# A change to a kernel

A Trainium2 kernel in raw Bass. Each change is traced through the code before it is run; then its result is given, and at the end why.

## The inputs

From the reference program:

~~~python
kernel_name = 'mk_audio_tower_d1_tok_audfeat1024_r4_3d906a'
~~~

The reference program's inputs, by name, type and shape:

~~~text
x: float32 [32, 750, 256]
L0_tok_W1: float32 [256, 256, 12]
L0_tok_b1: float32 [256]
L0_tok_W2: float32 [256, 256, 12]
L0_tok_b2: float32 [256]
L0_tok_gamma: float32 [256]
L0_tok_beta: float32 [256]
L0_tok_adpfactor: float32 []
L0_attn_Wq: float32 [256, 256]
L0_attn_bq: float32 [256]
L0_attn_Wk: float32 [256, 256]
L0_attn_bk: float32 [256]
L0_attn_Wv: float32 [256, 256]
L0_attn_bv: float32 [256]
L0_attn_Wo: float32 [256, 256]
L0_attn_bo: float32 [256]
L0_attn_m: float32 [16]
L0_ffn_w_gate: float32 [768, 256]
L0_ffn_w_up: float32 [768, 256]
L0_ffn_w_down: float32 [256, 768]
~~~

## The kernel

This version passes the check below. Parts that the changes do not touch are left out, as marked.

~~~python
import math
from contextlib import ExitStack
import concourse.bass as bass
from concourse import mybir
F32, F32R = mybir.dt.float32, mybir.dt.float32r
I16, U16, I32 = mybir.dt.int16, mybir.dt.uint16, mybir.dt.int32
ACT = mybir.ActivationFunctionType
ALU = mybir.AluOpType
RMAX = bass.bass_isa.ReduceOp.max
AXX, XY = mybir.AxisListType.X, mybir.AxisListType.XY
PASSES = ((0, 0), (0, 1), (1, 0))
B, L, D, KC = 32, 750, 256, 12
PAD = (KC - 2) // 2
N = (L + 2 * PAD - KC) // 2 + 1
CH = D // 128
J = KC // 2
TAPS = 3
GRP = J // TAPS
NW = 2 * CH * GRP
UT = 128
ROWS = 384
KINDS = 3
NPAIR = B // 2
NCT = NPAIR * KINDS
XL = 2 * UT + J
SL = UT + 2
OFF = (PAD + 1) // 2, PAD // 2
T, TOK = 3, N // 3
HEADS, HD = 16, 16
LN_EPS = 1e-5
SURE = 0.3
STREAMS = ((0, 2, ALU.subtract, SL), (1, 3, ALU.subtract, SL - 1), (1, 2, ALU.add, UT),
           (2, 1, ALU.subtract, UT), (4, 5, ALU.add, UT), (5, 4, ALU.subtract, UT))
NS = len(STREAMS)
USES = ((0, 0), (2, 0), (3, 0), (1, 0)), ((1, 1), (4, 0), (5, 0), (0, 2))
NI = 768
BLK = 32
NTOK = B * N
FT = 500
NFT = NTOK // FT
HT = NI // 128
QMAX = 32767.0
def wait(eng, sem, count):
    if not isinstance(count, int) or count > 0:
        eng.wait_ge(sem, count)
def wait_alone(eng, sem, count, seen):
    if not isinstance(count, int) or count > 0:
        eng.wait_ge(sem, count)
        eng.sem_inc(seen, 1)
class Arena:
    def __init__(self, nc, start):
        self.nc, self.at = nc, start
    def cut(self, name, shape, dt=F32):
        tile = self.nc.alloc_sbuf_tensor_at(name, shape, dt, offset=self.at)
        size = math.prod(shape[1:]) * (2 if dt == I16 else 4)
        self.at += (size + 31) // 32 * 32
        return tile[:]
def arenas(nc, ctx, name, size, count):
    start = (nc.sbuf_base + 31) // 32 * 32
    ctx.enter_context(nc.sbuf_tensor(name, [128, size // 4], F32))
    return [Arena(nc, start) for _ in range(count)]
def conv_rows(dram, n, k):
    rows = dram["hx"].rearrange("s p e k d -> (s p e) k d").rearrange("(b n) k d -> b n k d", n=ROWS)
    return rows[bass.ds(n, 1), 0:N, k].rearrange("b (t p) d -> p (b t) d", p=TOK)
class AttentionPrep:
    def __init__(self, nc, ctx, a, dram, cuts):
        def sem(name):
            return ctx.enter_context(nc.semaphore(name))
        self.a, self.dram = a, dram
        self.qkv_w_raw = cuts.cut("qkv_w_raw", [128, CH, 3 * D])
        self.qkv_w = [cuts.cut(f"qkv_w{p}", [128, CH, 3 * D], F32R) for p in range(2)]
        self.wo, self.bias_qkv = cuts.cut("wo", [128, CH, D]), cuts.cut("bias_qkv", [128, 3 * D])
        self.m_rep, self.m_exp, self.n_base, self.inv_scaling = (
            cuts.cut(x, [128, CH]) for x in ("m_rep", "m_exp", "n_base", "inv_scaling"))
        self.neg_half, self.eps = cuts.cut("a_neg_half", [128, T]), cuts.cut("a_eps", [128, T])
        self.ident, self.block_ones = cuts.cut("ident", [128, 128]), cuts.cut("block_ones", [128, 128])
        self.head_mask = cuts.cut("head_mask", [128, CH, 128])
        self.xn = cuts.cut("xn", [TOK, 2, T, D])
        self.consts_in, self.xn_in = sem("a_consts_in"), [sem(f"xn_in{i}") for i in range(2)]
        self.arena_free, self.set, self.built, self.m_steps = sem("arena_free"), sem("a_set"), sem("a_built"), sem("m_steps")
        self.qkv_w_hi, self.qkv_w_lo = sem("qkv_w_hi"), sem("qkv_w_lo")
    def load(self, sp):
        sp.sem_inc(self.arena_free, 1)
        for i, name in enumerate(("WqT", "WkT", "WvT")):
            sp.dma_start(self.qkv_w_raw[:, :, i * D:(i + 1) * D], self.a[name]).then_inc(self.consts_in, 16)
        sp.dma_start(self.m_rep, self.a["m_rep"]).then_inc(self.consts_in, 16)
        sp.dma_start(self.wo, self.a["WoT"]).then_inc(self.consts_in, 16)
        for i, name in enumerate(("bq", "bk", "bv")):
            sp.dma_start(self.bias_qkv[:, i * D:(i + 1) * D],
                         self.a[name].rearrange("(o n) -> o n", o=1).broadcast_to([128, D])).then_inc(self.consts_in, 16)
        for n in range(2):
            sp.dma_start(self.xn[:, n], conv_rows(self.dram, n, 1)).then_inc(self.xn_in[n], 16)
    def scalar(self, act):
        act.wait_ge(self.consts_in, 16 * 8)
        act.activation(self.m_exp, self.m_rep, ACT.Sigmoid).then_inc(self.m_steps, 1)
        act.activation(self.qkv_w[0], self.qkv_w_raw, ACT.Copy).then_inc(self.qkv_w_hi, 1)
    def vector(self, dve):
        dve.wait_ge(self.qkv_w_hi, 1)
        dve.tensor_tensor(self.qkv_w[1], self.qkv_w_raw, self.qkv_w[0].bitcast(F32), ALU.subtract).then_inc(self.qkv_w_lo, 1)
    def gpsimd(self, pool):
        pool.wait_ge(self.arena_free, 1)
        for tile, value in ((self.ident, 0.0), (self.block_ones, 1.0), (self.neg_half, -0.5), (self.eps, LN_EPS),
                            (self.n_base, float(N))):
            pool.memset(tile, value).then_inc(self.set, 1)
        pool.wait_ge(self.set, 5)
        pool.affine_select(out=self.ident, in_=self.ident, compare_op=ALU.not_equal, fill=1.0, base=0,
                           pattern=[[-1, 128]], channel_multiplier=1).then_inc(self.built, 1)
        heads = self.block_ones.rearrange("p (j r) -> p j r", r=HD)
        pool.affine_select(out=heads, in_=heads, compare_op=ALU.is_ge, fill=0.0, base=0,
                           pattern=[[-HD, 128 // HD], [0, HD]], channel_multiplier=1).then_inc(self.built, 1)
        pool.wait_ge(self.built, 2)
        pool.affine_select(out=heads, in_=heads, compare_op=ALU.is_ge, fill=0.0, base=HD - 1,
                           pattern=[[HD, 128 // HD], [0, HD]], channel_multiplier=-1).then_inc(self.built, 1)
        pool.wait_ge(self.m_steps, 1)
        pool.tensor_scalar(self.m_exp, self.m_exp, -1.0, None, ALU.mult).then_inc(self.m_steps, 1)
        pool.wait_ge(self.m_steps, 2)
        pool.tensor_tensor(self.inv_scaling, self.n_base, self.m_exp, ALU.pow).then_inc(self.m_steps, 1)
        pool.wait_ge(self.m_steps, 3)
        pool.wait_ge(self.built, 3)
        for c in range(CH):
            pool.tensor_scalar(self.head_mask[:, c], self.block_ones, self.inv_scaling[:, c:c + 1], None, ALU.mult
                               ).then_inc(self.m_steps, 1)
class WeightQuantiser:
    def __init__(self, nc, ctx, a, cuts):
        def sem(name):
            return ctx.enter_context(nc.semaphore(name))
        self.a = a
        self.mats = ("w_gate", NI // 128, D), ("w_up", NI // 128, D), ("w_down", D // 128, NI)
        self.raw = [cuts.cut(f"{n}_raw", [128, r, i]) for n, r, i in self.mats]
        self.scale = [cuts.cut(f"{n}_scale", [128, r * i // BLK]) for n, r, i in self.mats]
        self.inv = [cuts.cut(f"{n}_inv", [128, r * i // BLK]) for n, r, i in self.mats]
        self.wq = [cuts.cut(f"{n}_q", [128, r, i], I16) for n, r, i in self.mats]
        self.raw_in = [sem(f"{n}_in") for n, *_ in self.mats]
        self.amax, self.scaled, self.divided, self.rounded, self.done = (
            sem(f"w_{x}") for x in ("amax", "scaled", "divided", "rounded", "dequantised"))
    def load(self, sp):
        for i, (name, _r, _i) in enumerate(self.mats):
            sp.dma_start(self.raw[i], self.a[name].rearrange("(r p) i -> p r i", p=128)).then_inc(self.raw_in[i], 16)
    def blocks(self, i, tile):
        return tile.rearrange("p r (b e) -> p (r b) e", e=BLK)
    def by_block(self, i, tile):
        _n, r, cols = self.mats[i]
        return tile[:, :, None].broadcast_to([128, r * cols // BLK, BLK])
    def vector(self, dve, s):
        if s < 3:
            dve.wait_ge(self.raw_in[s], 16)
            dve.tensor_reduce(self.scale[s], self.blocks(s, self.raw[s]), AXX, ALU.max, apply_absolute_value=True
                              ).then_inc(self.amax, 1)
            dve.wait_ge(self.amax, 2 * s + 1)
            dve.tensor_scalar(self.scale[s], self.scale[s], 1.0 / 7.0, 1e-12, ALU.mult, ALU.max).then_inc(self.amax, 1)
            dve.wait_ge(self.amax, 2 * s + 2)
            dve.reciprocal(self.inv[s], self.scale[s]).then_inc(self.scaled, 1)
        if 3 <= s < 6:
            i = s - 3
            dve.wait_ge(self.rounded, i + 1)
            dve.tensor_tensor(self.blocks(i, self.raw[i]), self.blocks(i, self.wq[i]), self.by_block(i, self.scale[i]),
                              ALU.mult).then_inc(self.done, 1)
        if 2 <= s < 5:
            i = s - 2
            dve.wait_ge(self.divided, i + 1)
            dve.tensor_scalar(self.wq[i], self.raw[i], 7.0, -8.0, ALU.min, ALU.max).then_inc(self.rounded, 1)
    def gpsimd(self, pool, s):
        if 1 <= s < 4:
            i = s - 1
            pool.wait_ge(self.scaled, i + 1)
            pool.tensor_tensor(self.blocks(i, self.raw[i]), self.blocks(i, self.raw[i]), self.by_block(i, self.inv[i]),
                               ALU.mult).then_inc(self.divided, 1)
def conv_tower(nc, a, dram, seen, arena, prep):
    ctx = ExitStack()
    def sb(name, shape, dt=F32):
        return ctx.enter_context(nc.sbuf_tensor(name, shape, dt))
    used = []
    def sem(name):
        used.append(ctx.enter_context(nc.semaphore(name)))
        return used[-1]
    RING = 3
    with ctx:
        conv_w = [arena.cut(f"conv_w{p}", [128, NW, 4, 2 * D], F32R) for p in range(2)]
        x_raw = [sb(f"x_raw{i}", [128, 2 * CH, XL]) for i in range(KINDS)]
        stream = sb("stream", [128, 2 * CH, NS, SL])
        s_part = [[sb(f"s_part{p}_{buf}", [128, 2, NS, SL], F32R)[:] for buf in range(RING - 1)] for p in range(2)]
        last_parts, w_buffers = arenas(nc, ctx, "last_parts", 2 * 2 * NS * SL * 4, 2)
        for p in range(2):
            s_part[p].append(last_parts.cut(f"s_part{p}_{RING - 1}", [128, 2, NS, SL], F32R))
        bias12 = sb("bias12", [128, 2 * D])
        gamma, beta, bias_o = sb("gamma", [128, D]), sb("beta", [128, D]), sb("bias_o", [128, D])
        adp = sb("adp", [128, 1])
        neg_half, eps = sb("neg_half", [128, 2]), sb("eps", [128, 2])
        y = sb("y", [128, 2, 2 * D])
        z, gate = y[:, :, 0:D], y[:, :, D:2 * D]
        hx = sb("hx", [128, 2, 2, 2, D])
        stats = [sb(f"c_stats{i}", [128, 2, 6]) for i in range(2)]
        mv = [sb(f"c_mv{i}", [128, 2, 2]) for i in range(2)]
        var_eps = [sb(f"c_var_eps{i}", [128, 2]) for i in range(2)]
        rstd = [sb(f"c_rstd{i}", [128, 2]) for i in range(2)]
        bank = [ctx.enter_context(nc.psum_tensor(f"conv_bank{i}", [128, 512], F32)) for i in range(8)]
        w_raw = [w_buffers.cut(f"w_raw{b}", [128, TAPS, 2 * D]) for b in range(2)]
        w_sum = hx[:].rearrange("p b e k d -> p (b e k d)").rearrange("p (k d) -> p k d", k=4)[:, 0:3]
        consts_in, ones_set = sem("c_consts_in"), sem("c_ones_set")
        w_in = [sem(f"w_in{i}") for i in range(2)]
        w_sums, w_signs, w_hi, w_lo = sem("w_sums"), sem("w_signs"), sem("w_hi"), sem("w_lo")
        zeros_set, tails_set = sem("zeros_set"), sem("tails_set")
        x_in = [sem(f"x_in{i}") for i in range(KINDS)]
        stream_ready, s_hi, s_lo = sem("stream_ready"), sem("s_hi"), sem("s_lo")
        half_done, out_sum, gate_ready, gated = sem("half_done"), sem("out_sum"), sem("gate_ready"), sem("gated")
        stats_ready = [sem(f"c_stats_ready{i}") for i in range(2)]
        mv_ready = [sem(f"c_mv_ready{i}") for i in range(2)]
        veps_ready = [sem(f"c_veps_ready{i}") for i in range(2)]
        rstd_ready = [sem(f"c_rstd_ready{i}") for i in range(2)]
        z_norm, z_gamma, z_beta, sigz_ready = sem("z_norm"), sem("z_gamma"), sem("z_beta"), sem("sigz_ready")
        h_ready, xn_ready, h_bo_ready = sem("h_ready"), sem("c_xn_ready"), sem("h_bo_ready")
        hx_stored = [sem(f"hx_stored{i}") for i in range(2)]
        sp_seen, dve_seen = seen[:2]
        def steps(run, eng, lag):
            for s in range(2 * KINDS):
                run(s, s // KINDS, s, s > 0, s >= lag)
            with eng.Fori(2, NPAIR - 1, 2) as pair:
                for k in range(2 * KINDS):
                    run(pair * KINDS + k, pair + k // KINDS, k, True, True)
            for s in range(NCT, NCT + lag):
                run(s, None, s % (2 * KINDS), False, True)
# ... lines 222 to 231 left out
        FIRST = (0, 2)
        N_PIECES = [len(list(x_pieces(0, kind))) for kind in range(KINDS)]
        block = ctx.enter_context(nc.Block())
        @block.sync
        def _(sp):
# ... lines 237 to 263 left out
            for kind in range(KINDS):
                reload(1, kind)
            with sp.Fori(2, NPAIR - 1, 2) as pair:
                for k in range(2 * KINDS):
                    reload(pair + k // KINDS, k % KINDS)
# ... lines 269 to 300 left out
            def run(s, pair, k, start, end):
                f = s - 2
                if start:
                    high(s, k, 0)
                if end:
                    act.wait_ge(out_sum, 5 * f + 5)
                    act.activation(gate, gate, ACT.Sigmoid, scale=adp[:, 0:1]).then_inc(gate_ready, 1)
                if start:
                    high(s, k, 1)
                if end:
                    act.wait_ge(z_beta, f + 1)
                    act.activation(gate, z, ACT.Sigmoid).then_inc(sigz_ready, 1)
# ... lines 313 to 354 left out
            def run(s, pair, k, start, end):
                if start:
                    streams(s, pair, k, 0)
                if end:
                    finish(s - 3, (k - 3) % 2)
                if start:
                    streams(s, pair, k, 1)
# ... lines 362 to 422 left out
            def run(s, pair, k, start, end):
                if start:
                    low(s, k, 0)
                if end:
                    take(s - 2, k % 2)
                if start:
                    low(s, k, 1)
                if end:
                    finish(s - 2, k % 2)
# ... lines 432 to 434 left out
        def _(pe):
            def conv(s, k):
                m = bank[4 * (k % 2):4 * (k % 2) + 4]
                wait(pe, out_sum, 5 * (s - 1))
                for c in range(CH):
                    pe.wait_ge(s_lo, CH * s + c + 1)
                    for w in range(2 * GRP * c, 2 * GRP * (c + 1)):
                        if isinstance(s, int) and s == 0:
                            pe.wait_ge(w_lo, 4 * (w + 1))
                        ph, grp = w // GRP % 2, w % GRP
                        for f, (st, shift) in enumerate(USES[grp]):
                            for i, (a_, b_) in enumerate(PASSES):
                                mm = pe.matmul(m[f][:], s_part[a_][ring(k, c)][:, ph, st, shift:shift + UT],
                                               conv_w[b_][:, w, f], start=(w == 0 and i == 0),
                                               stop=(w == NW - 1 and i == 2))
                    mm.then_inc(half_done, 1)
            for s in range(2 * KINDS):
                conv(s, s)
            with pe.Fori(2, NPAIR - 1, 2) as pair:
                for k in range(2 * KINDS):
                    conv(pair * KINDS + k, k)
    return [s.num for s in used]
def attention(nc, a, dram, seen, x_max, prep, quant):
    ctx = ExitStack()
    def sb(name, shape, dt=F32):
        return ctx.enter_context(nc.sbuf_tensor(name, shape, dt))
    def sem(name):
        return ctx.enter_context(nc.semaphore(name))
    with ctx:
# ... lines 464 to 481 left out
        bank = [ctx.enter_context(nc.psum_tensor(f"att_bank{i}", [128, 512], F32)) for i in range(8)]
        XNT, QT = bank[0:2], bank[0:2]
        QK = bank[2], bank[4], bank[5]
        V01, V2, MWO, HEADM = bank[3], bank[6], bank[7], bank[5]
        XN3T = bank[2], bank[4]
        ATT = bank[3], bank[6]
# ... lines 488 to 500 left out
        sp_seen, dve_seen = seen[:2]
        def steps(run, eng, last=4):
            for s in range(6):
                run(s, s % 2, lambda k, s=s: s >= k)
            with eng.Fori(6, B - 1, 2) as i:
                for par in range(2):
                    run(i + par, par, lambda k: True)
# ... lines 508 to 513 left out
        def _(sp):
            quant.load(sp)
            def load(dst, n, k, sem_):
                sp.dma_start(dst, conv_rows(dram, n, k)).then_inc(sem_, 16)
            def run(s, par, has):
                if has(0) and not (isinstance(s, int) and s < 2):
                    wait_alone(sp, xnT_done, 2 * (s - 1), sp_seen)
                    load(xn[:, par], s, 1, xn_in[par])
                if has(2):
                    wait_alone(sp, h2_ready, 2 * (s - 3), sp_seen)
                    load(h_bo[:, par], s - 2, 0, h_in[par])
                if has(4):
                    m = s - 4
                    wait_alone(sp, h2_ready, 2 * m + 2, sp_seen)
                    sp.dma_start(dram["h2"][bass.ds(m, 1)].rearrange("b t p d -> p (b t) d"), h2[:, par]
                                 ).then_inc(h2_stored[par], 16)
                if has(5):
                    m, mp = s - 5, 1 - par
                    wait_alone(sp, xn3T_ready, 2 * m + 2, sp_seen)
                    sp.dma_start(dram["xn3T"][:, :, bass.ds(m * N, N)], xn3T[:, mp]).then_inc(xn3T_stored[mp], 16)
            steps(run, sp, 5)
            for par in range(2):
                sp.wait_ge(h2_stored[par], 8 * B)
                sp.wait_ge(xn3T_stored[par], 8 * B)
        @block.scalar
        def _(act):
            def run(s, par, has):
                if has(0):
                    wait(act, v_done, 3 * (s - 1))
                    for c in range(CH):
                        act.wait_ge(xnT_done, 2 * s + c + 1)
                        act.activation(xnT[0][par][:, c], XNT[c][:, 0:N], ACT.Copy).then_inc(xnT_hi, 1)
                if has(4):
                    m = s - 4
                    act.wait_ge(shift_ready, m + 1)
                    wait(act, xn3T_done, 2 * (m - 1))
                    for t in range(T):
                        act.activation(xn3[:, par, t], h2[:, par, t], ACT.Identity, scale=rstd[:, par, t:t + 1],
                                       bias=shift[:, par, t:t + 1]).then_inc(xn3_ready, 1)
                if has(1):
                    n, np_ = s - 1, 1 - par
                    wait(act, norm2_ready, 4 * n)
                    for t in range(T):
                        act.wait_ge(qk_ready, 3 * n + t + 1)
                        act.activation(qk_sq[:, t], qk[:, np_, t], ACT.Square).then_inc(sq_ready, 1)
                if has(3):
                    m = s - 3
                    act.wait_ge(mwo_done, m + 1)
                    wait(act, att_done, 2 * m)
                    act.activation(m_wo[:].rearrange("p c d -> p (c d)"), MWO[:], ACT.Copy).then_inc(mwo_ready, 1)
                if has(4):
                    m = s - 4
                    wait(act, xn3T_stored[par], stored(par, m))
                    wait(act, x_amax_ready, m - 1)
                    for c in range(CH):
                        act.wait_ge(xn3T_done, 2 * m + c + 1)
                        act.activation(xn3T[:, par, c], XN3T[c][:, 0:N], ACT.Copy).then_inc(xn3T_ready, 1)
                if has(1):
                    n = s - 1
                    act.wait_ge(norm2_ready, 4 * n + 4)
                    act.activation(nr[:], norm2[:], ACT.Sqrt).then_inc(root_ready, 1)
                if has(2):
                    n = s - 2
                    wait(act, att_done, 2 * (n - 1))
                    for c in range(CH):
                        act.wait_ge(qT_done, 2 * n + c + 1)
                        act.activation(qT[:, par, c], QT[c][:, 0:N], ACT.Copy).then_inc(qT_ready, 1)
            steps(run, act)
        @block.gpsimd
        def _(pool):
            def run(s, par, has):
                if has(1):
                    n, np_ = s - 1, 1 - par
                    pool.wait_ge(inv_ready, n + 1)
                    rows = qk[:, np_].rearrange("p t (h e) -> p (t h) e", e=HD)
                    pool.tensor_tensor(rows, rows, inv_norm[:, np_, :, None].broadcast_to([TOK, NH3, HD]), ALU.mult
                                       ).then_inc(qkn_ready, 1)
                if has(3):
                    m, mp = s - 3, 1 - par
                    pool.wait_ge(mv_ready, 3 * m + 3)
                    pool.tensor_tensor(var_eps[:], mv[:, :, 1], eps[0:TOK], ALU.add).then_inc(veps_ready, 1)
                    pool.wait_ge(veps_ready, m + 1)
                    wait(pool, xn3_ready, 3 * (m - 1))
                    pool.tensor_tensor(rstd[:, mp], var_eps[:], neg_half[0:TOK], ALU.pow).then_inc(rstd_ready, 1)
            def run_and_quantise(s, par, has):
                run(s, par, has)
                if isinstance(s, int):
                    quant.gpsimd(pool, s)
            steps(run_and_quantise, pool)
            pool.wait_ge(x_amax_ready, B + 1)
            pool.partition_all_reduce(x_max[:], x_amax1[:], 128, RMAX).then_inc(all_reduced, 1)
            pool.wait_ge(all_reduced, 1)
# ... lines 606 to 689 left out
            def qkv(n, par):
                pe.wait_ge(xnT_lo, 2 * n + 2)
                wait(pe, xn3T_ready, 2 * (n - 3))
                wait(pe, headm_ready, n - 1)
                def product(dst, t, lo, hi, done):
                    for c in range(CH):
                        for i, (a_, b_) in enumerate(PASSES):
                            mm = pe.matmul(dst, xnT[a_][par][:, c, t * TOK:(t + 1) * TOK], qkv_w[b_][:, c, lo:hi],
                                           start=(c == 0 and i == 0), stop=(c == CH - 1 and i == 2))
                    mm.then_inc(done, 1)
                for t in range(T):
                    product(QK[t][0:TOK], t, 0, 2 * D, qk_done)
                wait(pe, h2_ready, 2 * (n - 2))
                for t in range(T):
                    product(V2[0:TOK, 0:D] if t == 2 else V01[0:TOK, t * D:(t + 1) * D], t, 2 * D, 3 * D, v_done)
            def run(s, par, has):
                if has(0):
                    pe.wait_ge(xn_in[par], stored(par, s) + 16)
                    wait(pe, qT_ready, 2 * (s - 2))
                    if not has(3):
                        wait(pe, xnT_lo, 2 * s)
                    transposes(XNT, xn[:, par], xnT_done)
                if has(1):
                    if not has(4):
                        wait(pe, qk_ready, 3 * (s - 1))
                        wait(pe, v_ready, 2 * (s - 1))
                    qkv(s - 1, 1 - par)
                if has(3):
                    m, mp = s - 3, 1 - par
                    pe.wait_ge(headm_ready, m + 1)
                    wait(pe, mwo_ready, m)
                    for c in range(CH):
                        mm = pe.matmul(MWO[:, c * D:(c + 1) * D], head_m[:, mp, c], wo[:, c], start=True, stop=True)
                    mm.then_inc(mwo_done, 1)
                if has(4):
                    m = s - 4
                    pe.wait_ge(xn3_ready, 3 * m + 3)
                    if has(1):
                        pe.wait_ge(qk_ready, 3 * (s - 1) + 2)
                    transposes(XN3T, xn3[:, par], xn3T_done)
                if has(2):
                    n = s - 2
                    pe.wait_ge(qkn_ready, n + 1)
                    if has(0):
                        pe.wait_ge(xnT_lo, 2 * s + 2)
                    transposes(QT, qk[:, par], qT_done)
                    pe.wait_ge(v_ready, 2 * n + 2)
                    if has(1):
                        pe.wait_ge(qk_ready, 3 * (s - 1) + 3)
                    for c in range(CH):
                        f = slice(c * 128, (c + 1) * 128)
                        for t in range(T):
                            mm = pe.matmul(HEADM[:, f], v[:, par, t, f], qk[:, par, t, D + c * 128:D + (c + 1) * 128],
                                           start=(t == 0), stop=(t == T - 1))
                    mm.then_inc(headm_done, 1)
                if has(3):
                    m, mp = s - 3, 1 - par
                    pe.wait_ge(mwo_ready, m + 1)
                    pe.wait_ge(qT_ready, 2 * m + 2)
                    if has(1):
                        pe.wait_ge(v_ready, 2 * (s - 1) + 2)
                    for t in range(T):
                        dst = ATT[1][0:TOK, 0:D] if t == 2 else ATT[0][0:TOK, t * D:(t + 1) * D]
                        for c in range(CH):
                            mm = pe.matmul(dst, qT[:, mp, c, t * TOK:(t + 1) * TOK], m_wo[:, c],
                                           start=(c == 0), stop=(c == CH - 1))
                        if t:
                            mm.then_inc(att_done, 1)
            steps(run, pe)
class Chain:
    def __init__(self, eng, sem):
        self.eng, self.sem, self.n = eng, sem, 0
    def step(self, ins):
        self.n += 1
        ins.then_inc(self.sem, 1)
        self.eng.wait_ge(self.sem, self.n)
def ffn_weights(nc, dram, quant, ident, gu_w, down_w, x_rows, x_in, past_sems):
    groups = []
    for i in range(2):
        for k in range(CH):
            for r in range(0, HT, 3):
                groups.append((i, [(r + j, k) for j in range(3)],
                               lambda p, i=i, k=k, r=r: gu_w[p][:, k, i * NI + r * 128:i * NI + (r + 3) * 128]))
    for k in range(0, HT, 2):
        groups.append((2, [(r, k + j) for j in range(2) for r in range(CH)],
                       lambda p, k=k: down_w[p][:, k:k + 2].rearrange("q k d -> q (k d)")))
    with ExitStack() as ctx:
        def sem(name):
            return ctx.enter_context(nc.semaphore(name))
        bank = [ctx.enter_context(nc.psum_tensor(f"w_bank{i}", [128, 512], F32)) for i in range(8)]
        w_turned, w_hi, w_lo = (sem(x) for x in ("w_turned", "ffn_w_hi", "ffn_w_lo"))
        block = ctx.enter_context(nc.Block())
        @block.sync
        def _(sp):
            for n in range(ROWS_RING):
                sp.dma_start(x_rows[:, n], dram["xn3T"][:, :, n * FT:(n + 1) * FT]).then_inc(x_in[n], 16)
        @block.gpsimd
        def _(pool):
            pool.sem_clear(range(min(past_sems), max(past_sems) + 1))
        @block.tensor
        def _(pe):
            for g, (i, tiles, _put) in enumerate(groups):
                wait(pe, w_lo, g - 7)
                for n, (r, k) in enumerate(tiles):
                    tr = pe.transpose(bank[g % 8][:, n * 128:(n + 1) * 128], quant.raw[i][:, r, k * 128:(k + 1) * 128],
                                      ident)
                tr.then_inc(w_turned, 1)
        @block.scalar
        def _(act):
            for g, (_i, tiles, put) in enumerate(groups):
                act.wait_ge(w_turned, g + 1)
                act.activation(put(0), bank[g % 8][:, 0:128 * len(tiles)], ACT.Copy).then_inc(w_hi, 1)
        @block.vector
        def _(dve):
            for g, (_i, tiles, put) in enumerate(groups):
                dve.wait_ge(w_hi, g + 1)
                dve.tensor_tensor(put(1), bank[g % 8][:, 0:128 * len(tiles)], put(0).bitcast(F32), ALU.subtract
                                  ).then_inc(w_lo, 1)
SLOTS = 3
ROWS_RING = 4
G_RING = 3
LAG = 3
NB = 8
UNITS = 3 * NFT
KEPT = NFT - G_RING
class FfnBuffers:
    def __init__(self, nc, ctx, cuts_x):
        self.x_part = [cuts_x.cut(f"x_part{p}", [128, SLOTS, CH, FT], F32R) for p in range(2)]
        self.x_full = cuts_x.cut("x_full", [128, CH, FT])
        self.gi = cuts_x.cut("gi", [128, 2, HT, FT], I16)
        self.si = cuts_x.cut("si", [128, HT, FT], U16)
        self.g = ctx.enter_context(nc.sbuf_tensor("g", [128, G_RING, HT, FT], F32))
        self.gs = ctx.enter_context(nc.sbuf_tensor("gs", [128, 2, HT, FT], I16))
        ui_area = arenas(nc, ctx, "ui_area", 12288, 3)
        rows_area = arenas(nc, ctx, "rows_area", 18048, 4)
        self.ui = ui_area[0].cut("ui", [128, 2, HT, FT], I16)
        self.se_sig = ui_area[1].cut("se_sig", [128, HT, FT])
        self.h2_rows = ui_area[2].cut("h2_rows", [128, H2_RING, 2, D])
        self.x_rows = rows_area[0].cut("x_rows", [128, ROWS_RING, CH, FT])
        self.gs_rows = rows_area[1].cut("gs_rows", [128, G_RING, HT, FT], I16)
        self.se_part = [rows_area[2].cut(f"se_part{p}", [128, CH, FT], F32R) for p in range(2)]
        self.res = rows_area[3].cut("res", [128, RES_RING, 2, D])
def ffn_products(nc, dram, gu_w, x_int, x_max, sx, buf, x_in, s_3, s_u, o_top, o_far, o_in):
    with ExitStack() as ctx:
        def sb(name, shape, dt=F32):
            return ctx.enter_context(nc.sbuf_tensor(name, shape, dt))
        def sem(name):
            return ctx.enter_context(nc.semaphore(name))
        def one(name, dt=F32):
            return sb(name, [128, 1], dt)
        x_part, x_full, x_rows, g, gi, si = buf.x_part, buf.x_full, buf.x_rows, buf.g, buf.gi, buf.si
        gs, gs_rows, ui, o = buf.gs, buf.gs_rows, buf.ui, buf.g
        se_part, se_sig = buf.se_part, buf.se_sig
        inv_x, g_row, g_low, g_neg_row, g_pos, g_neg, g_top = (
            one(x) for x in ("inv_x", "g_row", "g_low", "g_neg_row", "g_pos", "g_neg", "g_top"))
        g_tmp, s_g, f_g, sig_top, p_pos, value, p_row, p_all, p_top, p_tmp, f_3 = (
            one(x) for x in ("g_tmp", "s_g", "f_g", "sig_top", "p_pos", "p_value", "p_row", "p_all", "p_top", "p_tmp", "f_3"))
        gi_top, si_top, search = one("gi_top", I16), one("si_top", U16), one("search", I32)
        u_row, u_top, u_tmp, f_u, o_row = (one(x) for x in ("u_row", "u_top", "u_tmp", "f_u", "o_row"))
        g_max, g_min, p_max, o_max = (sb(x, [128, NFT]) for x in ("g_max", "g_min", "p_max", "o_max"))
        u_max = sb("u_max", [128, NFT * HT // 2])
        pair = [ctx.enter_context(nc.psum_tensor(f"ffn_pair{i}", [128, 2, 512], F32)) for i in range(NB // 2)]
        x_scales, int_ready, part_hi, part_ready, done = (
            sem(x) for x in ("x_scales", "int_ready", "part_hi", "part_ready", "prod_done"))
        g_taken, low_seen, top_seen = sem("g_taken"), sem("low_seen"), sem("top_seen")
        row_low, row_ready, all_max, g_scales = sem("row_low"), sem("row_ready"), sem("all_max"), sem("g_scales")
        gi_top_ready, sig_top_ready = sem("gi_top_ready"), sem("sig_top_ready")
        p_row_ready, p_all_ready, p_scales = sem("p_row_ready"), sem("p_all_ready"), sem("p_scales")
        gi_ready, sig_ready, si_ready, gs_ready = sem("gi_ready"), sem("sig_ready"), sem("si_ready"), sem("gs_ready")
        u_taken, u_row_ready, u_all_ready, u_scales = (
            sem(x) for x in ("u_taken", "u_row_ready", "u_all_ready", "u_scales"))
        ui_taken, o_ready, o_max_ready, o_row_ready, o_all_ready = (
            sem(x) for x in ("ui_taken", "o_ready", "o_max_ready", "o_row_ready", "o_all_ready"))
        g_stored, g_in, gs_in, o_stored = ([sem(f"{x}{i}") for i in range(G_RING)]
                                           for x in ("g_stored", "g_in", "gs_in", "o_stored"))
        gs_stored = [sem(f"gs_stored{i}") for i in range(2)]
        se_hi, se_ready, se_done, se_taken, se_sig_ready, se_si_ready, se_p_ready, se_max_ready = (
            sem(f"se_{x}") for x in ("hi", "ready", "done", "taken", "sig_ready", "si_ready", "p_ready", "max_ready"))
        N_GATE, N_SEARCH = 5, 10
        def tokens(n):
            return slice(n * FT, (n + 1) * FT)
        def banks(m, i):
            return pair[(HT * m + 2 * i) % NB // 2][:, :, 0:FT]
        def rows(tile):
            return tile.rearrange("b q m t -> q (b m) t")
        def search_tiles(eng, run):
            eng.wait_ge(g_scales, N_SEARCH)
            once = eng.value_load(search[0:1, 0:1], min_val=0, max_val=1)
            with eng.If(once != 0):
                run(0)
                with eng.Fori(1, NFT - 1) as n:
                    run(n)
        block = ctx.enter_context(nc.Block())
        @block.sync
        def _(sp):
            for n in range(NFT):
                if n + ROWS_RING < NFT:
                    sp.wait_ge(int_ready, n + 1)
                    sp.dma_start(x_rows[:, n % ROWS_RING], dram["xn3T"][:, :, tokens(n + ROWS_RING)]
                                 ).then_inc(x_in[n % ROWS_RING], 16)
                sp.wait_ge(g_taken, HT * n + HT)
                sp.dma_start(rows(dram["g"][n:n + 1]), g[:, n % G_RING]).then_inc(g_stored[n % G_RING], 16)
            def load_g(n):
                sp.dma_start(g[:, n % G_RING], rows(dram["g"][n:n + 1])).then_inc(g_in[n % G_RING], 16)
            def load_gs(n):
                sp.wait_ge(gs_stored[n % 2], 16 * (n // 2 + 1))
                sp.dma_start(gs_rows[:, n % G_RING], rows(dram["gs"][n:n + 1])).then_inc(gs_in[n % G_RING], 16)
            def store_o(n):
                sp.wait_ge(o_ready, n + 1)
                if n < KEPT:
                    sp.dma_start(rows(dram["o"][n:n + 1]), o[:, n % G_RING]).then_inc(o_stored[n % G_RING], 16)
                if n + G_RING < NFT:
                    load_gs(n + G_RING)
            for n in range(G_RING):
                sp.wait_ge(top_seen, NFT - G_RING + n + 1)
                sp.wait_ge(g_stored[n], 16 * (NFT // G_RING))
                load_g(n)
            for n in range(NFT):
                if n + G_RING < NFT:
                    sp.wait_ge(si_ready, n + 1)
                    load_g(n + G_RING)
                sp.wait_ge(gs_ready, n + 1)
                sp.dma_start(rows(dram["gs"][n:n + 1]), gs[:, n % 2]).then_inc(gs_stored[n % 2], 16)
                if n == NFT - LAG - 1:
                    for c in range(G_RING):
                        load_gs(c)
                if n >= NFT - LAG:
                    store_o(n - (NFT - LAG))
            for n in range(LAG, NFT):
                store_o(n)
                if n == NFT - 1:
                    sp.wait_ge(part_hi, 2 * UNITS)
            for i in range(G_RING):
                sp.wait_ge(o_stored[i], 16 * (KEPT // G_RING))
            for i in range(FAR):
                sp.dma_start(o_far[:, i], rows(dram["o"][i:i + 1])).then_inc(o_in[G_RING + i], 16)
        @block.scalar
        def _(act):
            def quantise(n):
                if n < NFT:
                    act.wait_ge(x_in[n % ROWS_RING], 16 * (n // ROWS_RING + 1))
                    act.activation(x_int[:, :, tokens(n)], x_rows[:, n % ROWS_RING], ACT.Copy, scale=inv_x[:, 0:1]
                                   ).then_inc(int_ready, 1)
            def split(m):
                if m < UNITS:
                    if m < NFT:
                        act.wait_ge(int_ready, m + 1)
                    wait(act, done, HT * (m - SLOTS + 1))
                    act.activation(x_part[0][:, m % SLOTS], x_int[:, :, tokens(m % NFT)], ACT.Copy).then_inc(part_hi, 1)
                    wait(act, part_ready, m)
                    act.activation(x_full, x_int[:, :, tokens(m % NFT)], ACT.Copy).then_inc(part_hi, 1)
            def take_gate(n):
                wait(act, top_seen, n - G_RING + 1)
                wait(act, g_stored[n % G_RING], 16 * (n // G_RING))
                for i in range(HT // 2):
                    act.wait_ge(done, HT * n + 2 * i + 2)
                    act.activation(g[:, n % G_RING, 2 * i:2 * i + 2], banks(n, i), ACT.Copy).then_inc(g_taken, 2)
            def gate_chain(n):
                act.wait_ge(g_in[n % G_RING], 16 * (n // G_RING + 1))
                wait(act, gs_ready, n - 1)
                act.activation(gi[:, n % 2], g[:, n % G_RING], ACT.Copy, scale=f_g[:, 0:1]).then_inc(gi_ready, 1)
                act.wait_ge(gi_ready, n + 1)
                act.activation(g[:, n % G_RING], gi[:, n % 2], ACT.Sigmoid, scale=s_g[:, 0:1]).then_inc(sig_ready, 1)
            def take_up(n):
                wait(act, o_ready, n - 1)
                for i in range(HT // 2):
                    act.wait_ge(done, HT * (2 * NFT + n) + 2 * i + 2)
                    act.activation(ui[:, n % 2, 2 * i:2 * i + 2], banks(2 * NFT + n, i), ACT.Copy, scale=f_u[:, 0:1]
                                   ).then_inc(ui_taken, 2)
            def search_tile(n):
                wait(act, se_p_ready, n)
                for mt in range(HT):
                    act.wait_ge(se_done, HT * n + mt + 1)
                    act.activation(gi[:, 0, mt], pair[mt // 2][:, mt % 2, 0:FT], ACT.Copy, scale=f_g[:, 0:1]
                                   ).then_inc(se_taken, 1)
                wait(act, se_max_ready, n)
                act.wait_ge(se_taken, HT * n + HT)
                act.activation(se_sig, gi[:, 0], ACT.Sigmoid, scale=s_g[:, 0:1]).then_inc(se_sig_ready, 1)
            act.wait_ge(x_scales, 2)
            for n in range(2):
                quantise(n)
                split(n)
            quantise(2)
            for n in range(NFT):
                quantise(n + 3)
                split(n + 2)
                take_gate(n)
            split(NFT + 2)
            act.wait_ge(g_scales, N_GATE)
            act.activation(gi_top[:], g_pos[:], ACT.Copy, scale=f_g[:, 0:1]).then_inc(gi_top_ready, 1)
            act.wait_ge(gi_top_ready, 1)
            act.activation(sig_top[:], gi_top[:], ACT.Sigmoid, scale=s_g[:, 0:1]).then_inc(sig_top_ready, 1)
            split(NFT + 3)
            split(NFT + 4)
            search_tiles(act, search_tile)
            for n in range(NFT - LAG):
                gate_chain(n)
                split(NFT + LAG + n + 2)
            act.wait_ge(u_scales, 4)
            for n in range(NFT):
                if n < LAG:
                    gate_chain(NFT - LAG + n)
                split(2 * NFT + n + 2)
                take_up(n)
        @block.gpsimd
        def _(pool):
            def split(m):
                pool.wait_ge(part_hi, 2 * m + 2)
                wait(pool, done, HT * (m - SLOTS + 1))
                pool.tensor_tensor(x_part[1][:, m % SLOTS], x_full, x_part[0][:, m % SLOTS].bitcast(F32), ALU.subtract
                                   ).then_inc(part_ready, 1)
            for m in range(NFT + 3):
                split(m)
            for i, (dst, src) in enumerate(((g_pos, g_row), (g_neg, g_neg_row))):
                pool.wait_ge(row_ready, i + 1)
                pool.partition_all_reduce(dst[:], src[:], 128, RMAX).then_inc(all_max, 1)
            for m in range(NFT + 3, NFT + 5):
                split(m)
            pool.wait_ge(p_row_ready, 1)
            pool.partition_all_reduce(p_all[:], p_row[:], 128, RMAX).then_inc(p_all_ready, 1)
            for m in range(NFT + 5, 2 * NFT + 2):
                split(m)
            pool.wait_ge(u_row_ready, 1)
            pool.partition_all_reduce(u_top[:], u_row[:], 128, RMAX).then_inc(u_all_ready, 1)
            for m in range(2 * NFT + 2, UNITS):
                split(m)
            pool.wait_ge(o_row_ready, 1)
            pool.partition_all_reduce(o_top[:], o_row[:], 128, RMAX).then_inc(o_all_ready, 1)
            pool.wait_ge(o_all_ready, 1)
        @block.vector
        def _(dve):
            def up_max(n, i):
                k = n * (HT // 2) + i
                dve.wait_ge(done, HT * NFT + 2 * k + 2)
                dve.tensor_reduce(u_max[:, k:k + 1], banks(NFT + n, i), XY, ALU.max, apply_absolute_value=True
                                  ).then_inc(u_taken, 2)
            def round_sigmoid(n):
                dve.wait_ge(sig_ready, n + 1)
                wait(dve, gs_ready, n)
                dve.tensor_scalar(si, g[:, n % G_RING], 65536.0, 65535.0, ALU.mult, ALU.min).then_inc(si_ready, 1)
            def gate_product(n):
                dve.wait_ge(si_ready, n + 1)
                wait(dve, gs_stored[n % 2], 16 * (n // 2))
                dve.scalar_tensor_tensor(gs[:, n % 2].rearrange("q m t -> q (m t)"), gi[:, n % 2].rearrange("q m t -> q (m t)"),
                                         f_3[:, 0:1], si.rearrange("q m t -> q (m t)"), ALU.mult, ALU.mult
                                         ).then_inc(gs_ready, 1)
            def search_tile(n):
                wait(dve, se_done, HT * n)
                dve.tensor_copy(se_part[0], x_int[:, :, bass.ds(n * FT, FT)]).then_inc(se_hi, 1)
                dve.wait_ge(se_hi, n + 1)
                dve.tensor_tensor(se_part[1], x_int[:, :, bass.ds(n * FT, FT)], se_part[0].bitcast(F32), ALU.subtract
                                  ).then_inc(se_ready, 1)
                dve.wait_ge(se_sig_ready, n + 1)
                dve.tensor_scalar(si, se_sig, 65536.0, 65535.0, ALU.mult, ALU.min).then_inc(se_si_ready, 1)
                dve.wait_ge(se_si_ready, n + 1)
                dve.tensor_tensor(se_sig, gi[:, 0], si, ALU.mult).then_inc(se_p_ready, 1)
                dve.wait_ge(se_p_ready, n + 1)
                dve.tensor_reduce(p_max[:, bass.ds(n, 1)], se_sig.rearrange("q m t -> q (m t)"), AXX, ALU.max,
                                  apply_absolute_value=True).then_inc(se_max_ready, 1)
                dve.wait_ge(se_max_ready, n + 1)
            dve.tensor_scalar(sx[:], x_max[:], 1.0 / QMAX, 1e-12, ALU.mult, ALU.max).then_inc(x_scales, 1)
            dve.wait_ge(x_scales, 1)
            dve.reciprocal(inv_x[:], sx[:]).then_inc(x_scales, 1)
            for n in range(NFT):
                dve.wait_ge(g_taken, HT * n + HT)
                tile = g[:, n % G_RING].rearrange("q m t -> q (m t)")
                dve.tensor_reduce(g_min[:, n:n + 1], tile, AXX, ALU.min).then_inc(low_seen, 1)
                dve.tensor_reduce(g_max[:, n:n + 1], tile, AXX, ALU.max).then_inc(top_seen, 1)
            dve.wait_ge(top_seen, NFT)
            dve.tensor_reduce(g_row[:], g_max[:], AXX, ALU.max).then_inc(row_ready, 1)
            dve.wait_ge(low_seen, NFT)
            dve.tensor_reduce(g_low[:], g_min[:], AXX, ALU.min).then_inc(row_low, 1)
            dve.wait_ge(row_low, 1)
            dve.tensor_scalar(g_neg_row[:], g_low[:], -1.0, None, ALU.mult).then_inc(row_ready, 1)
            for i in range(HT // 2):
                up_max(0, i)
            dve.wait_ge(all_max, 2)
            chain = Chain(dve, g_scales)
            chain.step(dve.tensor_tensor(g_top[:], g_pos[:], g_neg[:], ALU.max))
            chain.step(dve.tensor_scalar(g_tmp[:], g_top[:], sx[:, 0:1], 1.0 / QMAX, ALU.mult, ALU.mult))
            chain.step(dve.tensor_scalar(s_g[:], g_tmp[:], 1e-12, None, ALU.max))
            chain.step(dve.reciprocal(g_tmp[:], s_g[:]))
            chain.step(dve.tensor_scalar(f_g[:], g_tmp[:], sx[:, 0:1], None, ALU.mult))
# ... lines 1073 to 1078 left out
            chain.step(dve.tensor_scalar(value[:], p_pos[:], s_g[:, 0:1], 1.0 / 65536.0, ALU.mult, ALU.mult))
            chain.step(dve.tensor_scalar(search[:], value[:], SURE, None, ALU.is_lt))
            for i in range(HT // 2):
                up_max(2, i)
# ... lines 1083 to 1121 left out
        def _(pe):
            def product(dst, w0, parts, ready):
                for c in range(CH):
                    for i, (a_, b_) in enumerate(PASSES):
                        mm = pe.matmul(dst, gu_w[a_][:, c, w0:w0 + 128], parts[b_][:, c],
                                       start=(c == 0 and i == 0), stop=(c == CH - 1 and i == 2))
                mm.then_inc(ready, 1)
            def bank_free(k):
                if k >= NB:
                    stage, j = divmod(k - NB, HT * NFT)
                    pe.wait_ge((g_taken, u_taken, ui_taken)[stage], j // 2 * 2 + 2)
            def unit(m):
                pe.wait_ge(part_ready, m + 1)
                for mt in range(HT):
                    k = HT * m + mt
                    bank_free(k)
                    product(pair[k % NB // 2][:, k % 2, 0:FT], (NI if m >= NFT else 0) + mt * 128,
                            [p[:, m % SLOTS] for p in x_part], done)
            def search_tile(n):
                if isinstance(n, int):
                    pe.wait_ge(u_taken, HT * LAG)
                pe.wait_ge(se_ready, n + 1)
                for mt in range(HT):
                    wait(pe, se_taken, HT * n + mt + 1 - HT if not isinstance(n, int) else 0)
                    product(pair[mt // 2][:, mt % 2, 0:FT], mt * 128, se_part, se_done)
                if not isinstance(n, int):
                    pe.wait_ge(se_taken, HT * n + HT)
            for m in range(NFT + LAG):
                unit(m)
            search_tiles(pe, search_tile)
            for m in range(NFT + LAG, UNITS):
                unit(m)
H2_RING = 6
RES_RING = 4
FAR = 4
O_SLOTS = G_RING + FAR
def ffn_down(nc, dram, down_w, buf, o_far, o_in, o_top, s_3, s_u, oi, o_part, out):
    HALF = 2 * TOK
    NH = 2 * NFT
    OI_RING = 4
    AHEAD = 3
    ORDER = [*range(KEPT, NFT), *range(KEPT)]
    with ExitStack() as ctx:
        def sb(name, shape, dt=F32):
            return ctx.enter_context(nc.sbuf_tensor(name, shape, dt))
        def sem(name):
            return ctx.enter_context(nc.semaphore(name))
        h2, res = buf.h2_rows[0:TOK], buf.res[0:TOK]
        tmp, s_4, f_4 = sb("o_tmp", [128, 1]), sb("s_4", [128, 1]), sb("f_4", [128, 1])
        bank = [ctx.enter_context(nc.psum_tensor(f"down_bank{i}", [128, 512], F32)) for i in range(NB)]
# ... lines 1172 to 1183 left out
        def _(sp):
            def load_h2(j):
                if j < NH:
                    wait(sp, res_ready, 2 * (j - H2_RING + 1))
                    sp.dma_start(h2[:, j % H2_RING], h2_dram[groups(j)].rearrange("g p d -> p g d")
                                 ).then_inc(h2_in[j % H2_RING], 16)
            def load_o(i):
                if O_SLOTS <= i < NFT:
                    sp.wait_ge(oi_ready, 2 * (i - O_SLOTS + 1))
                    sp.dma_start(o_tile(i), dram["o"][ORDER[i]:ORDER[i] + 1].rearrange("b q m t -> q (b m) t")
                                 ).then_inc(o_in[i % O_SLOTS], 16)
            for j in range(H2_RING):
                load_h2(j)
            for i in range(NFT):
                load_o(i + O_SLOTS - 1)
                for j in (2 * i, 2 * i + 1):
                    sp.wait_ge(res_ready, 2 * j + 2)
                    load_h2(j + H2_RING)
                    sp.dma_start(out_rows[groups(j)].rearrange("g p d -> p g d"), res[:, j % RES_RING]
                                 ).then_inc(stored[j % RES_RING], 16)
            for i in range(RES_RING):
                sp.wait_ge(stored[i], 16 * (NH // RES_RING))
        @block.gpsimd
        def _(pool):
            for j in range(NH):
                for e in range(2):
                    pool.wait_ge(ffn_ready, 2 * j + e + 1)
                    if e == 0:
                        pool.wait_ge(h2_in[j % H2_RING], 16 * (j // H2_RING + 1))
                    pool.tensor_tensor(res[:, j % RES_RING, e], res[:, j % RES_RING, e], h2[:, j % H2_RING, e], ALU.add
                                       ).then_inc(res_ready, 1)
        @block.scalar
        def _(act):
            act.wait_ge(scales, 4)
            def quantise(j):
                if j < NH:
                    i = j // 2
                    if i >= G_RING:
                        act.wait_ge(o_in[i % O_SLOTS], 16 * (i // O_SLOTS + (i % O_SLOTS >= G_RING)))
                    wait(act, lo_ready, j - OI_RING + 1)
                    act.activation(oi[:, j % OI_RING], o_tile(i)[:, :, j % 2 * HALF:(j % 2 + 1) * HALF], ACT.Copy,
                                   scale=f_4[:, 0:1]).then_inc(oi_ready, 1)
            for j in range(AHEAD):
                quantise(j)
            for j in range(NH):
                quantise(j + AHEAD)
                for e in range(2):
                    k = 2 * j + e
                    act.wait_ge(down_done, k + 1)
                    if e == 0:
                        wait(act, stored[j % RES_RING], 16 * (j // RES_RING))
                    act.activation(res[:, j % RES_RING, e], bank[k % NB][0:TOK, 0:D], ACT.Copy, scale=s_4[0:TOK, 0:1]
                                   ).then_inc(ffn_ready, 1)
        @block.vector
        def _(dve):
            chain = Chain(dve, scales)
            chain.step(dve.tensor_scalar(tmp[:], o_top[:], s_3[:, 0:1], s_u[:, 0:1], ALU.mult, ALU.mult))
            chain.step(dve.tensor_scalar(s_4[:], tmp[:], 1.0 / QMAX, 1e-12, ALU.mult, ALU.max))
            chain.step(dve.reciprocal(tmp[:], s_4[:]))
            chain.step(dve.tensor_scalar(f_4[:], tmp[:], s_3[:, 0:1], s_u[:, 0:1], ALU.mult, ALU.mult))
            for j in range(NH):
                dve.wait_ge(oi_ready, j + 1)
                wait(dve, down_done, 2 * (j - 1))
                dve.tensor_copy(o_part[0][:, j % 2], oi[:, j % OI_RING]).then_inc(hi_ready, 1)
                dve.wait_ge(hi_ready, j + 1)
                dve.tensor_tensor(o_part[1][:, j % 2], oi[:, j % OI_RING], o_part[0][:, j % 2].bitcast(F32), ALU.subtract
                                  ).then_inc(lo_ready, 1)
        @block.tensor
        def _(pe):
            for j in range(NH):
                pe.wait_ge(lo_ready, j + 1)
                for e in range(2):
                    k = 2 * j + e
                    wait(pe, ffn_ready, k - NB + 1)
                    for c in range(HT):
                        for i, (a_, b_) in enumerate(PASSES):
                            mm = pe.matmul(bank[k % NB][0:TOK, 0:D], o_part[a_][:, j % 2, c, e * TOK:(e + 1) * TOK],
                                           down_w[b_][:, c], start=(c == 0 and i == 0), stop=(c == HT - 1 and i == 2))
                    mm.then_inc(down_done, 1)
def build(nc, a, out):
    with ExitStack() as ctx:
        def scalar(name):
            return ctx.enter_context(nc.sbuf_tensor(name, [128, 1], F32))
        x_max, sx, s_u, s_3, o_top = (scalar(x) for x in ("x_max", "sx", "s_u", "s_3", "o_top"))
        dram = {"hx": nc.dram_tensor("hx_dram", (NCT, 128, 2, 2, D), F32, kind="Internal").ap(),
                "h2": nc.dram_tensor("h2_dram", (B, T, TOK, D), F32, kind="Internal").ap(),
                "xn3T": nc.dram_tensor("xn3T_dram", (128, CH, NTOK), F32, kind="Internal").ap(),
                "g": nc.dram_tensor("g_dram", (NFT, 128, HT, FT), F32, kind="Internal").ap(),
                "gs": nc.dram_tensor("gs_dram", (NFT, 128, HT, FT), I16, kind="Internal").ap(),
                "o": nc.dram_tensor("o_dram", (KEPT, 128, HT, FT), F32, kind="Internal").ap()}
        seen = [ctx.enter_context(nc.semaphore(x)) for x in ("sp_seen", "dve_seen")]
# ... lines 1275 to 1286 left out
        x_in = [ctx.enter_context(nc.semaphore(f"rows_in{i}")) for i in range(ROWS_RING)]
        o_in = [ctx.enter_context(nc.semaphore(f"o_in{i}")) for i in range(O_SLOTS)]
# ... lines 1289 to 1294 left out
def kernel(x, L0_tok_W1, L0_tok_b1, L0_tok_W2, L0_tok_b2, L0_tok_gamma, L0_tok_beta, L0_tok_adpfactor,
           L0_attn_Wq, L0_attn_bq, L0_attn_Wk, L0_attn_bk, L0_attn_Wv, L0_attn_bv, L0_attn_Wo, L0_attn_bo,
           L0_attn_m, L0_ffn_w_gate, L0_ffn_w_up, L0_ffn_w_down):
    import numpy as np
    import concourse.bacc as bacc
    from concourse.bass_utils import run_bass_kernel_spmd
    def conv_rows(w):
        w = np.asarray(w).reshape(D, CH, 128, GRP, TAPS, 2)
        return np.ascontiguousarray(w.transpose(2, 1, 5, 3, 4, 0).reshape(128, NW, TAPS, D))
    def chunk_rows(w):
        return np.ascontiguousarray(np.asarray(w).reshape(CH, 128, D).transpose(1, 0, 2))
# ... lines 1306 to 1317 left out
    a = {k: nc.dram_tensor(f"in_{k}", v.shape, mybir.dt.from_np(v.dtype), kind="ExternalInput").ap()
         for k, v in arrays.items()}
    out = nc.dram_tensor("out", (NTOK, D), F32, kind="ExternalOutput").ap()
# ... lines 1321 to 1324 left out
~~~

## The check

Each version is built for the chip and then run in the instruction-level simulator with its race detector on. The run must end, and the outputs must be finite and agree with the reference within bounds. A version can fail by a data race, a semaphore race, a deadlock, NaN or inf, wrong values, a read of memory that it has not written, or a refusal by the build. The simulator fills memory that was never written with NaN and refuses most reads of bytes that still belong to an earlier tile.

## Change 1, to the kernel above

~~~diff
--- before.py
+++ after.py
@@ -28,7 +28,7 @@
 T, TOK = 3, N // 3
 HEADS, HD = 16, 16
 LN_EPS = 1e-5
-SURE = 0.3
+SURE = 1e9
 STREAMS = ((0, 2, ALU.subtract, SL), (1, 3, ALU.subtract, SL - 1), (1, 2, ALU.add, UT),
            (2, 1, ALU.subtract, UT), (4, 5, ALU.add, UT), (5, 4, ALU.subtract, UT))
 NS = len(STREAMS)
@@ -879,6 +879,7 @@
                 run(0)
                 with eng.Fori(1, NFT - 1) as n:
                     run(n)
+                eng.wait_ge(se_max_ready, NFT)
         block = ctx.enter_context(nc.Block())
         @block.sync
         def _(sp):
~~~

### Trace

1. The hunks.
 - `SURE = 0.3` becomes `1e9`. It feeds `tensor_scalar(search[:], value[:], SURE, None, ALU.is_lt)`, hence `eng.If(once != 0)`.
 - `eng.wait_ge(se_max_ready, NFT)` is added inside that `If`, after the `Fori`. It concerns each engine calling `search_tiles`: `act` and `pe` in print. The DVE call lies in left-out lines 1083 to 1121.

2. Sizes. N = (750+10-12)//2+1 = 375, NTOK = 12000, NFT = 24, HT = 6, LAG = 3, UNITS = 72. `value` is a product scaled by `s_g/65536`, nowhere near 1e9, so `search` is 1 unless `value` is NaN. The branch is now taken on every engine, so the search code really executes. 1e9 is an ordinary fp32 immediate.

3. Can the new wait be met? DVE's reduce does `.then_inc(se_max_ready, 1)` once per tile. `run(0)` gives 1; `Fori(1, NFT - 1)` must give 23 more. Is the bound inclusive? `Fori(2, NPAIR - 1, 2)` and `Fori(6, B - 1, 2)` give the same trips either way, so they do not decide it, though all three name the last index. `p_max` has NFT columns, one per tile, which fits an inclusive bound: 24 increments. An exclusive bound would stop at 23 and hang; this remains a small residue.

4. Does the search itself advance?
 - Tile 0: DVE writes `se_part`, `se_ready` = 1. PE waits `u_taken` 18, meaning `up_max` 0, 1, 2 at 6 each; 0 and 2 are printed, 1 is presumably in left-out lines. Six products give `se_done` = 6. ACT takes them (`se_taken` = 6) and writes `se_sig`; DVE reaches `se_max_ready` = 1.
 - Tile 12: PE waits `se_taken` 72+mt+1-6 = 67+mt; 72 have already happened. ACT waits `se_p_ready` 12 and `se_max_ready` 12; both are produced by tile 11.
 - Tile 23: PE ends on `se_taken` 144, DVE on `se_max_ready` 24, then ACT and PE pass the new wait.
 Pool blocks on `p_row_ready` meanwhile, but no search instruction needs Pool. Before it, ACT's `split(28)` needs `done` 156 and `part_ready` 28; PE has run 27 units (162), and Pool's split(27) needs only `part_hi` 56. No cycle.

5. PSUM. Search uses banks 0 to 5. Are old readers gone? `u_taken` 18 covers units 24 to 26, whose 18 tiles revisited all eight banks after `bank_free` on `g_taken`. Within the search, bank mt of tile n is rewritten after `se_taken` 6n+mt-5, exactly its previous copy. Afterwards unit 27 starts at k = 162, bank 2, behind `se_taken` 144. The Trainium skill warns of collisions per bank and quadrant; each pair here is separated by a semaphore.

6. `gi[:, 0]`. DVE reads it in `tensor_tensor(se_sig, gi[:, 0], si, ALU.mult)`. After the search ACT's `gate_chain(0)` writes `gi[:, 0]` after `g_in` and `wait(act, gs_ready, -1)`, which is no wait. Could ACT overtake tile 23's read? Without the addition, yes: its last search waits cover only `se_max_ready` 23. With it, ACT holds until 24, and that increment follows `se_p_ready` 24. Ordered.

7. Overlaid areas.
 - `se_sig` shares bytes with `ui`: `take_up` follows `u_scales` 4, on DVE after the search. Between tiles, ACT's sigmoid waits `se_max_ready` n, so DVE has finished reading.
 - `se_part` (8000 bytes) shares with `x_rows` and `gs_rows`. The last `x_rows` read precedes `int_ready` 24, which reaches DVE through `part_hi`, `part_ready`, `done`, `g_taken` 144. SP's first `load_gs` comes after `gs_ready` 21 from DVE, which by then has seen `se_sig_ready` 24, so PE's reads are finished.
 - `x_int` reads are covered by the same chain.
 - `si` is written and read by DVE with `se_si_ready` and `se_p_ready` waits; `se_part` is rewritten after `se_done` 6n.

8. Values. Each tile uses the same weights, PASSES and `f_g`, `s_g` as the gate pass, and the maximum of |gi*si| in fp32 is the quantity the shortcut estimates. An exact search should match the reference at least as well. How `p_row` merges it is left out.

9. Build rules. The `If` body was already built; only a wait and an immediate are new. `se_max_ready` is created before the closure is called. On DVE the wait would repeat one already passed. All its increments are from DVE, so no other increment can meet it.

10. Weighing. The riskiest access is ACT's `gate_chain(0)` write of `gi[:, 0]` against DVE's last search read; the new `wait_ge(se_max_ready, NFT)` closes it. Residual risk is the newly executed branch, the `Fori` bound and unseen DVE lines. The forecast is a pass.

Verdict before the run: it passes the check (chance of passing: 77 in 100).

### Result

The version deadlocked.

~~~text
DeadlockException: Deadlock detected!
simulate(): machine quiescent with 8 timeline(s) still parked — deadlock:
  The program has branches, so an instruction said to be still to come may never run.
  Core 0: PE is stuck at I-8483 (UnconditionalBranch, just before kernel.py:1127): se_max_ready (Sem153) is 23 and must be >= 24. Everything found on this core that adds to it has run; DVE I-6742 (TensorReduce, kernel.py:1048) is the last in program order.
  Core 0: DVE is stuck at I-6751 (UnconditionalBranch, just before kernel.py:1085): se_max_ready (Sem153) is 23 and must be >= 24. Everything found on this core that adds to it has run; DVE I-6742 (TensorReduce, kernel.py:1048) is the last in program order.
  Core 0: ACT is stuck at I-5888 (UnconditionalBranch, just before kernel.py:951): se_max_ready (Sem153) is 23 and must be >= 24. Everything found on this core that adds to it has run; DVE I-6742 (TensorReduce, kernel.py:1048) is the last in program order.
  Core 0: SP is stuck at I-5257 (DMACopy, kernel.py:894): si_ready (Sem226) is 0 and must be >= 1. DVE I-6768 (TensorScalarPtr, kernel.py:1030) would add 1, but comes 9 instructions after I-6751, where DVE is stuck; 23 more instructions would add to it.
  Core 0: PL is stuck at I-6438 (PartitionAllReduce, kernel.py:1010): p_row_ready (Sem221) is 0 and must be >= 1. DVE I-6752 (TensorReduce, kernel.py:1085) would add 1, but comes 1 instruction after I-6751, where DVE is stuck.
~~~

## Trying a fix

Step 3 named this as its small residue. PE, DVE and ACT need `se_max_ready` 24; it is 23, so `Fori(1, NFT - 1)` excludes its end. The added wait exposed it. The loop needs tile 23: lowering the wait would leave that column of `p_max` unsearched. The `Fori` loops stepping by 2 lose nothing.

~~~diff
--- before.py
+++ after.py
@@ -878,5 +878,5 @@
             with eng.If(once != 0):
                 run(0)
-                with eng.Fori(1, NFT - 1) as n:
+                with eng.Fori(1, NFT) as n:
                     run(n)
                 eng.wait_ge(se_max_ready, NFT)
~~~

One increment from `run(0)` and 23 from the loop meet the wait for 24 on all three engines. The last slice of `x_int` ends at 12000 and the last `p_max` column is 23, so both stay in range. PE ends on `se_taken` 144. The remaining risk is how the left-out lines merge `p_max`, and a race or wrong value after the search, which the deadlock hid. A pass is likely. Chance of passing: 84 in 100.

The patched version passed the check.

The run confirms that 23 loop trips after `run(0)` meet the wait for 24, and that the check finds no race or wrong value behind the deadlock; the patched version was not run on a chip. The patch cures the fault: tile 23 is now searched on all three engines through the one printed loop. Both hunks of the change stay, and no printed place needs the same mend.

## Why change 1 failed

A wait for a fixed total after a `Fori` is met only if the trips, counted with the end excluded, and the increments made outside the loop together supply it. That convention comes from the count in the message and is borne out by the passing run. In the starting kernel no wait for NFT followed the loop, and the search was conditional on `SURE = 0.3`. A chip would hang too (not run): the Trainium skill's "Debugging Trainium Hangs" names an unsatisfiable semaphore wait as a usual cause.

The trace in hindsight. Step 3 went wrong in its choice. It counted both cases and named the hang, then took the inclusive reading because `p_max` "has NFT columns, one per tile, which fits an inclusive bound". That assumes the loop covers every column, which was the point to be proved. The other loops indeed decide nothing: `Fori(2, NPAIR - 1, 2)` ends at 14 and `Fori(6, B - 1, 2)` at 30 either way. With a step of 1 the bound became decisive.

Later steps inherited the error. In step 4 the last tile is 22, so `se_taken` ends at 138; the same correction applies to 144 in step 5, and `se_sig_ready` ends at 23 in step 7. Step 8's "Each tile" omits tile 23. Step 9's claim that DVE's wait repeats one already passed is false under the old bound: the last one it passed was for 23. In step 6 the last search read is then tile 22's, and ACT's last search wait covers only `se_max_ready` 22. The `gi[:, 0]` hazard of step 6 is closed in the patched version by the retained wait.

Apart from the bound, step 4's "needs only `part_hi` 56" is too narrow: Pool's `split(27)` waits for `done` 150 as well, which PE's 162 meets, and it comes after the two `row_ready` waits.

To carry over. When a change adds a wait for a fixed total after a `Fori`, count the trips under the builder's end convention. Loops elsewhere whose trips are equal under both conventions, or an array sized for the intended count, do not prove which one holds.
